# A change to a kernel

A Trainium2 kernel in raw Bass. Each change is traced through the code before it is run; then its result is given, and at the end why.

## The inputs

From the reference program:

~~~python
kernel_name = 'mk_seq_preln_d1_jaxref_r4_f59a8b'
~~~

The reference program's inputs, by name, type and shape:

~~~text
L0_attn_inputs: float32 [2, 1024, 1024]
L0_attn_conv_w: float32 [3, 1024, 768]
L0_attn_conv_b: float32 [768]
L0_attn_wq: float32 [256, 16, 64]
L0_attn_bq: float32 [16, 64]
L0_attn_wk: float32 [256, 16, 64]
L0_attn_bk: float32 [16, 64]
L0_attn_wv: float32 [256, 16, 64]
L0_attn_bv: float32 [16, 64]
L0_attn_wo: float32 [16, 64, 256]
L0_attn_bo: float32 [256]
L0_attn_proj_w: float32 [256, 1024]
L0_attn_proj_b: float32 [1024]
L0_ffn_W_base: float32 [1024, 1024]
L0_ffn_b_base: float32 [1024]
L0_ffn_lora_A: float32 [16, 8, 1024]
L0_ffn_lora_B: float32 [16, 1024, 8]
L0_ffn_router_W: float32 [16, 1024]
L0_ffn_router_b: float32 [16]
L0_ffn_domain_prior: float32 [16]
L0_ffn_active: int32 [4]
~~~

## The kernel

This version passes the check below. Parts that the changes do not touch are left out, as marked.

~~~python
import math
from contextlib import ExitStack
import concourse.bass as bass
from concourse import mybir
F32 = mybir.dt.float32
F32R = mybir.dt.float32r
I32 = mybir.dt.int32
ALU = mybir.AluOpType
ACT = mybir.ActivationFunctionType
AX_X = mybir.AxisListType.X
P = 128
N, L, DM = 2, 1024, 1024
W, H, DH = 256, 16, 64
TOK = N * L
DC = DM // P
MC = 3 * W // P
WC = W // P
LT = L // P
PAIRS = L // 2
NV = 4
EPS = 1e-5
HW_ = H * DH
GB = 2
GT = GB * P
BANK = 512
E_TOT, E_ACT, RANK = 16, 4, 8
ER = E_ACT * RANK
PRIOR_EPS = 1e-12
LORA_SCALE = 16.0 / 8.0
MASKED = -1e30
def wait(eng, sem, count):
    if isinstance(count, int) and count <= 0:
        return
    eng.wait_ge(sem, count)
class Space:
    def __init__(self, nc, ctx, prefix):
        self.nc, self.ctx, self.prefix = nc, ctx, prefix
    def sb(self, name, shape, dtype=F32):
        return self.ctx.enter_context(self.nc.sbuf_tensor(f"{self.prefix}_{name}", shape, dtype))
    def ps(self, name, shape):
        return self.ctx.enter_context(self.nc.psum_tensor(f"{self.prefix}_{name}", shape, F32))
    def sem(self, name):
        return self.ctx.enter_context(self.nc.semaphore(f"{self.prefix}_{name}"))
def three_pass(pe, out, w_hi, w_lo, x_hi, x_lo, first, last):
    pe.matmul(out, w_hi, x_hi, start=first, stop=False)
    pe.matmul(out, w_hi, x_lo, start=False, stop=False)
    return pe.matmul(out, w_lo, x_hi, start=False, stop=last)
def size_of(shape):
    return -(-4 * math.prod(shape[1:]) // 32) * 32
def place(nc, offset, tensors):
    out = []
    for name, shape, dtype in tensors:
        out.append(nc.alloc_sbuf_tensor_at(name, shape, dtype, offset=offset))
        offset += size_of(shape)
    return out
def network(nc, ident, x, conv_w, conv_b, wq, wk, wv, wo, pw, bq, bk, bv, bo, pb, w_base, b_base, lora_a, lora_b, router_w, router_b,
            prior, active, c_dram, x1, out):
    STEPS = MC * N
    ORDER = [(0, 0), (0, 1), (1, 0), (0, 2), (1, 1), (0, 3), (1, 2), (1, 3)]
    ORDER += [(st, p) for st in range(2, STEPS) for p in range(DC // 2)]
    NK = len(ORDER)
    AT = {pair: k for k, pair in enumerate(ORDER)}
    NATIVE = (0, 1, MC)
    native = [st in NATIVE for st, _ in ORDER]
    split_no = [sum(not f for f in native[:k]) for k in range(NK)]
    RR, WR = 3, 2
    LAST_USE = {0: 1, 1: MC}
    DVE_SCALES = (2, 5, LT - 1)
    U_AT = {-1: (0, 0), 0: (0, 2), 1: (0, 4), 2: (0, 6), 21: (1, 0), 22: (1, 2), 23: (1, 4), 25: (1, 6)}
    HIGH_AT = {0: (0, 0), 1: (0, 2), 2: (0, 4), 3: (0, 6), 22: (1, 0), 23: (1, 2), 24: (1, 4), 26: (1, 6)}
    LOW_AT = {3: (0, 0), 5: (0, 2), 7: (0, 4), 8: (0, 6), 26: (1, 0), 27: (1, 2), 28: (1, 4), 29: (1, 6)}
    TURN_AT = {21: 0, 22: 2, 23: 4, 25: 6}
    EVAC_AT = {AT[st, DC // 2 - 1] + 1: st for st in range(STEPS)}
    STATS_AT = {9 + j: j for j in range(LT)}
    LOAD_AT = {1 + j: j for j in range(LT)}
    QK_AT, C0_AT = 34, 36
    def unit(st, c):
        return 2 * AT[st, c // 2] + c % 2
    def act_scaled(n, j):
        return (LT - len(DVE_SCALES)) * n + sum(i not in DVE_SCALES for i in range(j + 1))
    def splits(k):
        return 0 <= k < NK and not native[k]
    NG = TOK // GT
    NP = H // 2
    NJ = NP * NG
    UN = 2 * GB
    OC = HW_ // P
    VT = GB * HW_ // BANK
    YT = GB * DM // BANK
    SC, NRM, TR, PV, OT, AO = 2, 3, 4, 5, 6, 7
    HEAD = 3
    def v_unit(g, i):
        n = i - (4 if g == 0 else 3)
        return n if g < NG and 0 <= n < VT else None
    def y_unit(g, i):
        e, n = (g - 1, 0) if i == NP - 1 else (g - 2, i + 1)
        return (e, n) if 0 <= e < NG and n < YT else None
    def vcols(n):
        return n % 2, slice(n // 2 * BANK, (n // 2 + 1) * BANK)
    def ycols(n):
        return n // 2, slice(n % 2 * BANK, (n % 2 + 1) * BANK)
    TT = TOK // P
    Z = ER + E_ACT
    WZ = Z + DM
    NB = 3
    COLS = ((0, 354), (354, 708), (708, WZ))
    OFF = (Z, 0, 0)
    OUT = tuple((lo + off - Z, hi - Z) for (lo, hi), off in zip(COLS, OFF))
    KB = 3 * ER + 2
    XS = 4
    with ExitStack() as ctx:
        sp = Space(nc, ctx, "net")
        CHUNK = size_of([P, NV, PAIRS])
        base = nc.sbuf_base
        XH, XL = base, base + DC * CHUNK
        RAW = base + 2 * DC * CHUNK
        SH = RAW + size_of([P, RR, 2, 5, P]) + 2 * size_of([P, WR, 2, NV, P]) + size_of([P, PAIRS, 2])
        WQK = size_of([P, 2, WC, HW_])
# ... lines 119 to 131 left out
        c_lo, qf, kf = place(nc, XH, (("c_lo", [P, 2, MC, GT], F32R), ("qf", [P, 2, GT], F32), ("kf", [P, 2, GT], F32)))
        pr, pT, mask, negmax, rsum, rrec, ba_c, a_raw, r_raw, act_sb, lbias, logp, lsum, stats, mv, vareps, rstd, logit, fnegmax, expl, esum, erec, alpha, az = \
            place(nc, XL, (
                ("pr", [P, 4, UN, P], F32), ("pT", [P, 2, GB, 2 * P], F32), ("mask", [P, P], F32), ("negmax", [P, 2, UN], F32),
                ("rsum", [P, 2, UN], F32), ("rrec", [P, 4, UN], F32), ("ba_c", [P, WC], F32),
                ("a_raw", [P, DC, ER], F32), ("r_raw", [P, E_ACT, DC], F32), ("act_sb", [1, E_ACT], I32), ("lbias", [P, 2, E_ACT], F32),
# ... lines 138 to 141 left out
        wv_raw, = place(nc, XH + 3 * CHUNK, (("wv_raw", [P, WC, HW_], F32),))
        vf, a_hi, a_lo, oT_hi, oT_lo = place(nc, XL + 2 * CHUNK, (
            ("vf", [P, GB, HW_], F32), ("a_hi", [P, WC, GT], F32R), ("a_lo", [P, WC, GT], F32R),
            ("oT_hi", [P, 2, GT], F32R), ("oT_lo", [P, 2, GT], F32R)))
        wo_hi, wo_lo = place(nc, XH + 4 * CHUNK, (("wo_hi", [P, OC, W], F32R), ("wo_lo", [P, OC, W], F32R)))
# ... lines 147 to 149 left out
        xr, c1_hi, azs, azsT = place(nc, XH + 6 * CHUNK, (
            ("xr", [P, GB, DM], F32), ("c1_hi", [P, MC, GT], F32R), ("azs", [P, 2, KB], F32R), ("azsT", [KB, 2, P], F32R)))
        pb_r, x1t_0, x1t_1, fxn_0 = place(nc, XL + 6 * CHUNK, (("pb_r", [P, DM], F32), ("x1t_0", [P, DM], F32), ("x1t_1", [P, DM], F32),
                                                               ("fxn_0", [P, DM], F32)))
# ... lines 154 to 169 left out
        ptp = psum[:, 3]
        op = psum[:, 4, 0:GT].rearrange("p (b t) -> p b t", b=GB)
        ap_ = psum[:, 5].rearrange("p (d t) -> p d t", d=WC)
        vy = (psum[:, 6], psum[:, 7])
# ... lines 174 to 177 left out
        names = ("power_ready", "pads_ready", "stats_done", "mv_done", "var_ready", "rstd_ready", "shift_ready", "xn_act", "xn_dve",
# ... lines 179 to 182 left out
                 "xr_loaded", "pb_loaded", "c_loaded", "bvo_done", "ba_ready", "mask0", "mask_ready", "c_hi_ready", "c_lo_ready",
                 "v_done", "v_ready", "qk_done", "qk_ready", "sc_done", "max_ready", "exp_ready", "rrec_ready", "p_ready",
                 "pT_done", "pT_ready", "o_done", "oT_hi_ready", "oT_lo_ready", "a_step", "a_hi_ready", "a_lo_ready", "xb_ready", "yy_done",
                 "x1_ready", "x1_stored",
                 "active_loaded", "az_loaded", "b_loaded", "lbias_loaded", "fw_loaded", "az_split_hi", "az_split_lo", "b_split_hi", "b_split_lo",
# ... lines 188 to 195 left out
        def turned(n, i):
            if n == 0:
                return acc[i % 4 // 2][:, 2 * (i % 2):2 * (i % 2) + 2, :]
            return acc[0 if i < 6 else 1][:, 2 * (i % 2):2 * (i % 2) + 2, :]
        def is_step(jj):
            return 0 <= jj < NJ
        @block.sync
        def _(sync):
            def load_x(n, j):
                sync.dma_start(xn[:, j], x[n, j * P:(j + 1) * P, :]).then_inc(x_loaded[j], 16)
            def load_raw(k):
                st, p = ORDER[k]
                if k >= RR:
                    if native[k - RR]:
                        sync.wait_ge(s["unit_done"], 2 * (k - RR) + 2)
                    else:
                        sync.wait_ge(s["w_lo_ready"], split_no[k - RR] + 1)
                sync.dma_start(raw[:, k % RR, :, 0:3], conv_w[st % MC, :, 2 * p:2 * p + 2]).then_inc(raw_loaded[k % RR], 16)
            def store_c(st):
                n, m = st // MC, st % MC
                sync.wait_ge(s["cy_ready"], st + 1)
                sync.dma_start(c_dram[m, :, n * L:(n + 1) * L], cy[:].rearrange("p i k -> p (i k)")).then_inc(s["c_stored"], 16)
            def load_c(g):
                sync.dma_start(c_raw[:], c_dram[:, :, GT * g:GT * (g + 1)].rearrange("m p l -> p m l")).then_inc(s["c_loaded"], 16)
# ... lines 220 to 245 left out
            def x_rows(t, g):
                return t[GT * g:GT * (g + 1), :].rearrange("(k p) d -> p k d", p=P)
            def load_tile(t):
                sync.wait_ge(s["x1_stored"], 16 * (t // GB + 1))
                sync.dma_start(x1t[t % XS][:], x1[t * P:(t + 1) * P]).then_inc(f_loaded[t % XS], 16)
            def attention_step(g, i):
                if i == 3:
# ... lines 253 to 255 left out
                    if 0 <= g - 1 < NG:
                        if g == 1:
                            sync.dma_start(pb_r[:], pb.to_broadcast([P, DM])).then_inc(s["pb_loaded"], 16)
                        wait(sync, s["x1_stored"], 16 * (g - 1))
                        sync.dma_start(xr[:], x_rows(x.rearrange("n l d -> (n l) d"), g - 1)).then_inc(s["xr_loaded"], 16)
                if i == 7 and g + 2 < NG:
# ... lines 262 to 278 left out
                if (g, i) == (7, 4):
                    sync.wait_ge(s["c_lo_ready"], 2 * (NG - 1))
                    sync.wait_ge(s["v_done"], VT * (NG - 1))
                    sync.wait_ge(s["qk_done"], NP * (NG - 1))
                    load_tile(2)
                    load_tile(3)
                if (g, i) == (8, 0):
                    sync.wait_ge(s["qk_done"], NJ)
                    sync.wait_ge(s["v_done"], VT * NG)
                    for e in range(E_ACT):
                        expert = sync.value_load(act_sb[0:1, e:e + 1], min_val=0, max_val=E_TOT - 1)
# ... lines 290 to 311 left out
        def _(pool):
            def power(n, j):
                pool.wait_ge(s["var_ready"], LT * n + j + 1)
                pool.tensor_tensor(crstd[:, j:j + 1], cvareps[:, j:j + 1], mhalf[:], ALU.pow).then_inc(s["rstd_ready"], 1)
            def mix(k):
                r = raw[:, k % RR]
                pool.wait_ge(raw_loaded[k % RR], 16 * (k // RR + 1))
                pool.tensor_tensor(r[:, :, 3], r[:, :, 1], r[:, :, 2], ALU.add).then_inc(s["sum_ready"], 1)
                pool.wait_ge(s["sum_ready"], k + 1)
                pool.tensor_tensor(r[:, :, 4], r[:, :, 3], r[:, :, 0], ALU.subtract)
                pool.tensor_tensor(r[:, :, 3], r[:, :, 3], r[:, :, 0], ALU.add).then_inc(s["mix_ready"], 1)
            def c_low(g, h):
                m = slice(3 * h, 3 * h + 3)
                pool.wait_ge(s["c_hi_ready"], 2 * (g - 1) + h + 1)
                wait(pool, s["qk_done"], NP * (g - 1))
                wait(pool, s["v_done"], VT * (g - 1))
                pool.tensor_tensor(c_lo[:, g % 2, m], c_raw[:, m], c_hi[g % 2][:, m], ALU.subtract).then_inc(s["c_lo_ready"], 1)
            def tile_power(t):
                pool.wait_ge(s["fvar_ready"], t + 1)
                pool.tensor_tensor(rstd[:, t % 2], vareps[:, t % 2], mhalf[:], ALU.pow).then_inc(s["frstd_ready"], 1)
            def attention_step(g, i):
# ... lines 333 to 336 left out
                if g + 1 < NG and i in (4, 6):
                    c_low(g + 1, (i - 4) // 2)
                if 0 <= g - 1 < NG and i in (5, 7):
                    k = (i - 5) // 2
                    if i == 5:
# ... lines 342 to 360 left out
            pool.affine_select(out=mask[:], in_=mask[:], compare_op=ALU.is_ge, fill=MASKED, base=0,
                               pattern=[[-1, P]], channel_multiplier=1).then_inc(s["mask_ready"], 1)
            for J in range((NG + 1) * NP):
                attention_step(J // NP, J % NP)
            def store(t):
                pool.wait_ge(s["y_ready"], NB * (t + 1))
                pool.dma_start(out[t * P:(t + 1) * P], y[:, t % 2]).then_inc(y_stored[t % 2], 16)
# ... lines 368 to 374 left out
        def _(act):
            def scale(n, j):
                act.wait_ge(s["shift_ready"], act_scaled(n, j))
                act.activation(xn[:, j], xn[:, j], ACT.Identity, bias=cshift[:, j:j + 1], scale=crstd[:, j:j + 1]).then_inc(s["xn_act"], 1)
            def tile_out(j):
                act.wait_ge(s["transposed"], j + 1)
                act.activation(xT[:, :, 1 + j * P:1 + (j + 1) * P], turned(0, j).rearrange("p b (c t) -> p (b c) t", t=P),
                               ACT.Copy).then_inc(s["xT_ready"], 1)
            def chunk_out(c):
                act.wait_ge(s["transposed"], LT + c + 1)
                act.wait_ge(s["unit_done"], unit(MC - 1, c) + 1)
                act.activation(xT[:, c, 1:L + 1], turned(1, c).rearrange("p b t -> p (b t)"), ACT.Copy).then_inc(s["xT_ready"], 1)
            def high_input(n, c):
                act.wait_ge(s["u_ready"], DC * n + c + 1)
                act.activation(x_hi[:, c], u[:, c], ACT.Copy).then_inc(s["x_hi_ready"], 1)
            def high_weight(k):
                r = split_no[k]
                act.wait_ge(s["mix_ready"], k + 1)
                if r >= WR:
                    earlier = [i for i in range(NK) if splits(i) and split_no[i] == r - WR][0]
                    act.wait_ge(s["unit_done"], 2 * earlier + 2)
                act.activation(w_hi[:, r % WR], raw[:, k % RR, :, 1:5], ACT.Copy).then_inc(s["w_hi_ready"], 1)
            def evacuate(st):
                if st == 0:
                    act.wait_ge(s["bias_loaded"], 16)
                act.wait_ge(s["unit_done"], unit(st, DC - 1) + 1)
                wait(act, s["c_stored"], 16 * st)
                m = st % MC
                act.activation(cy[:, :, 1], acc[st % 2][:, Q1, :], ACT.Identity, bias=cb_c[:, m:m + 1], scale=0.5).then_inc(s["p1_ready"], 1)
            def conv_slot(k):
# ... lines 405 to 411 left out
                if k in HIGH_AT:
                    n, c = HIGH_AT[k]
                    high_input(n, c)
                    high_input(n, c + 1)
                if k - 1 in STATS_AT and STATS_AT[k - 1] not in DVE_SCALES:
                    scale(1, STATS_AT[k - 1])
                if k == QK_AT:
# ... lines 419 to 424 left out
            def attention_step(g, i):
                J = NP * g + i
                jj = J - OT
                if is_step(jj):
                    act.wait_ge(s["o_done"], jj + 1)
                    wait(act, s["a_step"], jj - 1)
                    act.activation(oT_hi[:, jj % 2], op.rearrange("p b t -> p (b t)"), ACT.Copy).then_inc(s["oT_hi_ready"], 1)
                jj = J - TR
                if is_step(jj):
                    act.wait_ge(s["pT_done"], jj + 1)
                    wait(act, s["o_done"], jj - 1)
                    act.activation(pT[:, jj % 2].rearrange("p b t -> p (b t)"), ptp, ACT.Copy).then_inc(s["pT_ready"], 1)
                jj = J - SC
                if is_step(jj):
                    act.wait_ge(s["max_ready"], jj + 1)
                    wait(act, s["rrec_ready"], jj - 1)
                    for un in range(UN):
                        e = act.activation(pr[:, jj % 4, un], pr[:, jj % 4, un], ACT.Exp, bias=negmax[:, jj % 2, un:un + 1], scale=-1.0,
                                           accum_out=rsum[:, jj % 2, un:un + 1])
                    e.then_inc(s["exp_ready"], 1)
                if is_step(J):
                    act.wait_ge(s["qk_done"], J + 1)
                    wait(act, s["sc_done"], J - 1)
                    act.activation(qf[:, J % 2], qkp[:, 0], ACT.Identity, bias=bqk_c[:, 0, i:i + 1])
                    act.activation(kf[:, J % 2], qkp[:, 1], ACT.Identity, bias=bqk_c[:, 1, i:i + 1]).then_inc(s["qk_ready"], 1)
                if g + 1 < NG and i in (3, 4):
                    m = slice(3 * (i - 3), 3 * (i - 3) + 3)
                    act.wait_ge(s["c_loaded"], 16 * (g + 1))
                    act.activation(c_hi[(g + 1) % 2][:, m], c_raw[:, m], ACT.Copy).then_inc(s["c_hi_ready"], 1)
                n = v_unit(g, i)
                if n is not None:
                    k, cols = vcols(n)
                    act.wait_ge(s["v_done"], VT * g + n + 1)
                    act.activation(vf[:, k, cols], vy[n % 2], ACT.Copy).then_inc(s["v_ready"], 1)
                if i == 6 and 0 <= g - 1 < NG:
                    act.wait_ge(s["a_step"], NP * g)
                    wait(act, s["yy_done"], YT * (g - 1))
                    for d in range(WC):
                        a = act.activation(a_hi[:, d], ap_[:, d], ACT.Identity, bias=ba_c[:, d:d + 1])
                    a.then_inc(s["a_hi_ready"], 1)
                if (g, i) == (0, 4):
                    act.wait_ge(s["wo_loaded"], 16)
                    for k in range(2):
                        act.activation(wo_hi[:, 4 * k:4 * k + 4], wo_raw[:, 4 * k:4 * k + 4], ACT.Copy).then_inc(s["wo_hi_ready"], 1)
                if (g, i) in ((1, 1), (1, 2)):
                    act.wait_ge(s["pw_loaded"], 16)
                    act.activation(pw_hi[:, i - 1], pw_raw[:, i - 1], ACT.Copy).then_inc(s["pw_hi_ready"], 1)
            def high_values():
                act.wait_ge(s["wv_loaded"], 16)
                for k in range(WC):
                    act.activation(wv_hi[:, k], wv_raw[:, k], ACT.Copy).then_inc(s["wv_hi_ready"], 1)
            def high_dense(c):
                act.wait_ge(s["qk_done"], NJ)
                act.wait_ge(s["fw_loaded"], 16 * DC)
                act.activation(fw_hi[:, c, Z:WZ], fw_raw[:, c, Z:WZ], ACT.Copy).then_inc(s["fw_hi_ready"], 1)
            def tile_xT(t):
                for h in range(2):
                    act.wait_ge(s["fturned"], 2 * t + h + 1)
                    if h == 0:
                        wait(act, s["y_done"], NB * (t - 1))
                    act.activation(xT_hi[:, t % 2, 4 * h:4 * h + 4].rearrange("p c t -> p (c t)"), tp[h], ACT.Copy).then_inc(s["xT_hi_ready"], 1)
            def drain_step(J):
                if J == NJ:
                    high_dense(0)
                if J == NJ + 1:
                    high_dense(1)
                if J == NJ + 2:
                    act.wait_ge(s["az_loaded"], 32 * E_ACT)
                    act.activation(fw_hi[:, :, 0:ER], a_raw[:], ACT.Copy)
                    act.activation(fw_hi[:, :, ER:Z], r_raw[:].rearrange("p e c -> p c e"), ACT.Copy).then_inc(s["az_split_hi"], 1)
                    high_dense(2)
                    high_dense(3)
                if J == NJ + 3:
                    high_dense(4)
                    tile_xT(0)
                if J == NJ + 4:
                    high_dense(5)
                    high_dense(6)
                if J == NJ + 5:
                    high_dense(7)
                    act.wait_ge(s["logp_in"], 1)
                    act.activation(logp[:], lbias[:, 1], ACT.Ln).then_inc(s["logp_ready"], 1)
                if J == NJ + 6:
                    act.wait_ge(s["b_loaded"], 16 * (E_ACT + 1))
                    act.activation(b_hi[:], b_raw[:], ACT.Copy).then_inc(s["b_split_hi"], 1)
            for j in range(LT):
                if j not in DVE_SCALES:
                    scale(0, j)
                if j:
                    tile_out(j - 1)
            tile_out(LT - 1)
            for k in range(NK - 1):
                conv_slot(k)
            attention_step(0, 0)
            attention_step(0, 1)
            high_values()
            attention_step(0, 2)
            evacuate(STEPS - 1)
            for J in range(HEAD, NJ):
                attention_step(J // NP, J % NP)
            for J in range(NJ, NJ + NP):
                attention_step(J // NP, J % NP)
                drain_step(J)
            for t in range(TT):
                act.wait_ge(s["fmax_ready"], t + 1)
                act.activation(expl[:], logit[:], ACT.Exp, bias=fnegmax[:], accum_out=esum[:]).then_inc(s["fexp_ready"], 1)
                act.wait_ge(s["azT_done"], t + 1)
                wait(act, s["y_done"], NB * (t - 1))
                act.activation(azsT[:, t % 2], yp[1 - t % 2][0][0:KB, 0:P], ACT.Copy).then_inc(s["azsT_ready"], 1)
                if t + 1 < TT:
                    tile_xT(t + 1)
        @block.vector
        def _(dve):
            def statistics(n, j):
                k = LT * n + j
                dve.wait_ge(x_loaded[j], 16 * (n + 1))
                wait(dve, s["mv_done"], k)
                dve.bn_stats(cstats[:, 0], xn[:, j, 0:DM // 2])
                dve.bn_stats(cstats[:, 1], xn[:, j, DM // 2:DM]).then_inc(s["stats_done"], 1)
                dve.wait_ge(s["stats_done"], k + 1)
                dve.bn_aggr(cmv[:, j], cstats[:]).then_inc(s["mv_done"], 1)
                dve.wait_ge(s["mv_done"], k + 1)
                dve.tensor_scalar(cvareps[:, j:j + 1], cmv[:, j, 1:2], EPS, None, ALU.add).then_inc(s["var_ready"], 1)
            def finish(n, j):
                dve.wait_ge(s["rstd_ready"], LT * n + j + 1)
                if j in DVE_SCALES:
                    dve.tensor_scalar(xn[:, j], xn[:, j], cmv[:, j, 0:1], crstd[:, j:j + 1], ALU.subtract, ALU.mult).then_inc(s["xn_dve"], 1)
                else:
                    dve.scalar_tensor_tensor(cshift[:, j:j + 1], cmv[:, j, 0:1], -1.0, crstd[:, j:j + 1], ALU.mult, ALU.mult).then_inc(s["shift_ready"], 1)
            def transform(n, c):
                dve.wait_ge(s["xT_ready"], LT if n == 0 else LT + c + 1)
                d01, d23 = (xT[:, c, a:a + L].rearrange("p (i b) -> p b i", b=2) for a in (0, 2))
                dve.tensor_tensor(u[:, c, 0:2], d01, d23, ALU.subtract)
                dve.tensor_tensor(u[:, c, 2], xT[:, c, 1:L + 1:2], xT[:, c, 2:L + 2:2], ALU.add)
                dve.tensor_tensor(u[:, c, 3], xT[:, c, 2:L + 2:2], xT[:, c, 1:L + 1:2], ALU.subtract).then_inc(s["u_ready"], 1)
            def pads(c):
                dve.wait_ge(s["unit_done"], unit(MC - 1, c + 1) + 1)
                dve.memset(xT[:, c:c + 2, 0:1], 0.0)
                dve.memset(xT[:, c:c + 2, L + 1:L + 2], 0.0).then_inc(s["pads_ready"], 1)
                dve.wait_ge(s["pads_ready"], 2 + c // 2)
            def low_input(n, c):
                dve.wait_ge(s["x_hi_ready"], DC * n + c + 1)
                dve.wait_ge(s["unit_done"], unit(LAST_USE[n], c) + 1)
                dve.tensor_tensor(x_lo[:, c], u[:, c], x_hi[:, c], ALU.subtract).then_inc(s["x_lo_ready"], 1)
            def low_weight(k):
                r = split_no[k]
                dve.wait_ge(s["w_hi_ready"], r + 1)
                dve.tensor_tensor(w_lo[:, r % WR], raw[:, k % RR, :, 1:5], w_hi[:, r % WR], ALU.subtract).then_inc(s["w_lo_ready"], 1)
            def outputs(st):
                a = acc[st % 2]
                dve.wait_ge(s["p1_ready"], st + 1)
                dve.scalar_tensor_tensor(cy[:, :, 0], a[:, Q2, :], 0.5, cy[:, :, 1], ALU.mult, ALU.add)
                dve.scalar_tensor_tensor(cy[:, :, 1], a[:, Q2, :], -0.5, cy[:, :, 1], ALU.mult, ALU.add).then_inc(s["mixed"], 1)
                dve.wait_ge(s["mixed"], st + 1)
                dve.tensor_tensor(cy[:, :, 0], a[:, Q0, :], cy[:, :, 0], ALU.add)
                dve.tensor_tensor(cy[:, :, 1], cy[:, :, 1], a[:, Q3, :], ALU.subtract).then_inc(s["cy_ready"], 1)
# ... lines 581 to 599 left out
                if k == QK_AT + 1:
                    for i in range(2):
                        dve.wait_ge(s["qk_w_hi_ready"], i + 1)
                        dve.tensor_tensor(wqk_lo[:, i], wqk_raw[:, i], wqk_hi[:, i], ALU.subtract).then_inc(s["qk_w_lo_ready"], 1)
            def attention_step(g, i):
                J = NP * g + i
                jj = J - NRM
                if is_step(jj):
                    dve.wait_ge(s["exp_ready"], jj + 1)
                    wait(dve, s["p_ready"], jj - 3)
                    dve.reciprocal(rrec[:, jj % 4], rsum[:, jj % 2]).then_inc(s["rrec_ready"], 1)
                jj = J - SC
                if is_step(jj):
                    dve.wait_ge(s["sc_done"], jj + 1)
                    wait(dve, s["pT_done"], jj - 3)
                    for un in range(UN):
                        b, h = un // 2, un % 2
                        m = dve.tensor_tensor_reduce(out=pr[:, jj % 4, un], in0=scp[:, h, b * P:(b + 1) * P], in1=mask[:], scale=-DH ** -0.5,
                                                     scalar=-MASKED, op0=ALU.add, op1=ALU.min, accum_out=negmax[:, jj % 2, un:un + 1])
                    m.then_inc(s["max_ready"], 1)
                jj = J - OT
                if is_step(jj):
                    dve.wait_ge(s["oT_hi_ready"], jj + 1)
                    dve.tensor_tensor(oT_lo[:, jj % 2], op.rearrange("p b t -> p (b t)"), oT_hi[:, jj % 2], ALU.subtract).then_inc(s["oT_lo_ready"], 1)
                if i == 6 and 0 <= g - 1 < NG:
                    dve.wait_ge(s["a_hi_ready"], g)
                    for d in range(WC):
                        a = dve.scalar_tensor_tensor(a_lo[:, d], ap_[:, d], ba_c[:, d:d + 1], a_hi[:, d], ALU.add, ALU.subtract)
                    a.then_inc(s["a_lo_ready"], 1)
                yu = y_unit(g, i)
                if yu:
                    e, n = yu
                    dve.wait_ge(s["yy_done"], YT * e + n + 1)
                    if n % 2 == 0:
                        dve.wait_ge(s["xb_ready"], GB * e + n // 2 + 1)
                    k, cols = ycols(n)
                    dve.tensor_tensor(xr[:, k, cols], vy[n % 2], xr[:, k, cols], ALU.add).then_inc(s["x1_ready"], 1)
                if (g, i) == (0, 6):
                    dve.wait_ge(s["bvo_done"], 1)
                    dve.tensor_tensor(ba_c[:], ap_[:, 0, 0:WC], bo_c[:], ALU.add).then_inc(s["ba_ready"], 1)
                    for k in range(2):
                        dve.wait_ge(s["wo_hi_ready"], k + 1)
                        dve.tensor_tensor(wo_lo[:, 4 * k:4 * k + 4], wo_raw[:, 4 * k:4 * k + 4], wo_hi[:, 4 * k:4 * k + 4], ALU.subtract).then_inc(s["wo_lo_ready"], 1)
                if (g, i) in ((1, 2), (1, 3)):
                    dve.wait_ge(s["pw_hi_ready"], i - 1)
                    dve.tensor_tensor(pw_lo[:, i - 2], pw_raw[:, i - 2], pw_hi[:, i - 2], ALU.subtract).then_inc(s["pw_lo_ready"], 1)
            def tile_statistics(t):
                par = t % 2
                dve.wait_ge(f_loaded[t % XS], 16 * (t // XS + 1))
                wait(dve, s["fmv_done"], t - 1)
                dve.bn_stats(stats[:, par, 0], x1t[t % XS][:, 0:DM // 2])
                dve.bn_stats(stats[:, par, 1], x1t[t % XS][:, DM // 2:DM]).then_inc(s["fstats_done"], 1)
            def variance(t):
                par = t % 2
                dve.wait_ge(s["fstats_done"], t + 1)
                dve.bn_aggr(mv[:, par], stats[:, par]).then_inc(s["fmv_done"], 1)
                dve.wait_ge(s["fmv_done"], t + 1)
                dve.tensor_scalar(vareps[:, par], mv[:, par, 1:2], EPS, None, ALU.add).then_inc(s["fvar_ready"], 1)
            def tile_scale(t):
                par = t % 2
                dve.wait_ge(s["frstd_ready"], t + 1)
                wait(dve, s["fturned"], 2 * (t - 1))
                if t == 1:
                    dve.wait_ge(s["pT_done"], NJ)
                dve.tensor_scalar(fxn[par][:], x1t[t % XS][:], mv[:, par, 0:1], rstd[:, par], ALU.subtract, ALU.mult).then_inc(s["fxn_ready"], 1)
            def low_xT(t):
                for h in range(2):
                    dve.wait_ge(s["xT_hi_ready"], 2 * t + h + 1)
                    dve.tensor_tensor(xT_lo[:, t % 2, 4 * h:4 * h + 4].rearrange("p c t -> p (c t)"), tp[h],
                                      xT_hi[:, t % 2, 4 * h:4 * h + 4].rearrange("p c t -> p (c t)"), ALU.subtract).then_inc(s["xT_lo_ready"], 1)
            def gate(t):
                par = t % 2
                zp = yp[par][0]
                dve.wait_ge(s["z_done"], t + 1)
                wait(dve, s["fexp_ready"], t)
                dve.tensor_tensor(logit[:], zp[:, ER:Z], lsum[:], ALU.add).then_inc(s["logit_ready"], 1)
                if t + 1 < TT:
                    variance(t + 1)
                dve.wait_ge(s["logit_ready"], t + 1)
                dve.tensor_reduce(fnegmax[:], logit[:], AX_X, ALU.max, negate=True).then_inc(s["fmax_ready"], 1)
                dve.wait_ge(s["fexp_ready"], t + 1)
                dve.reciprocal(erec[:], esum[:]).then_inc(s["rec_ready"], 1)
# ... lines 682 to 686 left out
                dve.wait_ge(s["az_ready"], t + 1)
                wait(dve, s["azT_done"], t - 1)
                dve.tensor_copy(azs[:, par, 0:ER], az[:]).then_inc(s["azs_hi_ready"], 1)
                dve.tensor_copy(azs[:, par, 2 * ER:3 * ER], az[:])
                dve.wait_ge(s["azs_hi_ready"], t + 1)
                dve.tensor_tensor(azs[:, par, ER:2 * ER], az[:], azs[:, par, 0:ER], ALU.subtract).then_inc(s["azs_ready"], 1)
            def tile_outputs(t, b):
                dve.wait_ge(s["y_done"], NB * t + b + 1)
                if b == 0:
                    wait(dve, y_stored[t % 2], 16 * (t // 2))
                lo, hi = OUT[b]
                dve.tensor_tensor(y[:, t % 2, lo:hi], yp[t % 2][b][:, OFF[b]:OFF[b] + hi - lo], x1t[t % XS][:, lo:hi], ALU.add).then_inc(s["y_ready"], 1)
            def low_dense(c):
                dve.wait_ge(s["fw_hi_ready"], c + 1)
                dve.tensor_tensor(fw_lo[:, c, Z:WZ], fw_raw[:, c, Z:WZ], fw_hi[:, c, Z:WZ], ALU.subtract).then_inc(s["fw_lo_ready"], 1)
            def drain_step(J):
                if J == NJ - 16:
                    tile_statistics(0)
                if J == NJ - 15:
                    variance(0)
                if J == NJ - 13:
                    tile_scale(0)
                    dve.memset(azs[:, :, 3 * ER:KB].bitcast(F32), 1.0).then_inc(s["ones_ready"], 1)
                    dve.wait_ge(s["lbias_loaded"], 32 * E_ACT)
                    dve.tensor_scalar(lbias[:, 1], lbias[:, 1], PRIOR_EPS, None, ALU.add).then_inc(s["logp_in"], 1)
                if J == NJ:
                    low_dense(0)
                if J == NJ + 1:
                    low_dense(1)
                if J == NJ + 2:
                    dve.wait_ge(s["az_split_hi"], 1)
                    dve.tensor_tensor(fw_lo[:, :, 0:ER], a_raw[:], fw_hi[:, :, 0:ER], ALU.subtract)
                    dve.tensor_tensor(fw_lo[:, :, ER:Z], r_raw[:].rearrange("p e c -> p c e"), fw_hi[:, :, ER:Z], ALU.subtract).then_inc(s["az_split_lo"], 1)
                    low_dense(2)
                    low_dense(3)
                if J == NJ + 3:
                    low_dense(4)
                    low_xT(0)
                if J == NJ + 4:
                    low_dense(5)
                    low_dense(6)
                if J == NJ + 5:
                    low_dense(7)
                    dve.wait_ge(s["logp_ready"], 1)
                    dve.tensor_tensor(lsum[:], logp[:], lbias[:, 0], ALU.add).then_inc(s["lsum_ready"], 1)
                if J == NJ + 6:
                    dve.wait_ge(s["b_split_hi"], 1)
                    dve.tensor_tensor(b_lo[:], b_raw[:], b_hi[:], ALU.subtract).then_inc(s["b_split_lo"], 1)
            dve.memset(xT[:, :, 0:1], 0.0)
            dve.memset(xT[:, :, L + 1:L + 2], 0.0).then_inc(s["pads_ready"], 1)
            for j in range(LT):
                statistics(0, j)
                if j:
                    finish(0, j - 1)
            finish(0, LT - 1)
            dve.wait_ge(s["pads_ready"], 1)
            for k in range(-1, NK - 1):
                conv_slot(k)
                if k == NK - 4:
                    dve.wait_ge(s["unit_done"], unit(STEPS - 1, 1) + 1)
                    dve.wait_ge(s["c0_hi_ready"], 1)
                    dve.tensor_tensor(c_lo[:, 0], c_raw[:], c0_hi[:], ALU.subtract).then_inc(s["c0_lo_ready"], 1)
            for k in range(WC):
                dve.wait_ge(s["wv_hi_ready"], k + 1)
                dve.tensor_tensor(wv_lo[:, k], wv_raw[:, k], wv_hi[:, k], ALU.subtract).then_inc(s["wv_lo_ready"], 1)
            dve.wait_ge(s["mask_ready"], 1)
            for J in range(HEAD):
# ... lines 754 to 774 left out
        def _(pe):
            def normalised(n, j):
                wait(pe, s["xn_dve"], LT * n + j + 1 - act_scaled(n, j))
                pe.wait_ge(s["xn_act"], act_scaled(n, j))
            def transpose_tile(j):
                normalised(0, j)
                wait(pe, s["xT_ready"], j - 3)
                for c in range(DC):
                    t = pe.transpose(turned(0, j)[:, c // 4, (c % 4) * P:(c % 4 + 1) * P], xn[:, j, c * P:(c + 1) * P], ident[:])
                t.then_inc(s["transposed"], 1)
            def transpose_chunk(c):
                if c in (0, 6):
                    pe.wait_ge(s["cy_ready"], MC - 1 if c == 0 else MC)
                if c == 0:
                    normalised(1, LT - 1)
                if 2 <= c < 6:
                    pe.wait_ge(s["xT_ready"], LT + c - 1)
                for j in range(LT):
                    t = pe.transpose(turned(1, c)[:, j // 4, (j % 4) * P:(j % 4 + 1) * P], xn[:, j, c * P:(c + 1) * P], ident[:])
                t.then_inc(s["transposed"], 1)
            def native_unit(k, st, c):
                n = st // MC
                pe.wait_ge(s["u_ready"], DC * n + c + 1)
                for v in range(NV):
                    mm = pe.matmul(acc[st % 2][:, v, :], raw[:, k % RR, c % 2, 1 + v], u[:, c, v], start=c == 0, stop=c == DC - 1)
                mm.then_inc(s["unit_done"], 1)
            def split_unit(k, st, c):
                if st - 1 in NATIVE and st not in NATIVE:
                    pe.wait_ge(s["x_lo_ready"], DC * (st // MC) + c + 1)
                r = split_no[k]
                for v in range(NV):
                    mm = three_pass(pe, acc[st % 2][:, v, :], w_hi[:, r % WR, c % 2, v], w_lo[:, r % WR, c % 2, v],
                                    x_hi[:, c, v], x_lo[:, c, v], c == 0, c == DC - 1)
                mm.then_inc(s["unit_done"], 1)
            def conv_slot(k):
                st, p = ORDER[k]
# ... lines 811 to 813 left out
                if p == 0:
                    wait(pe, s["cy_ready"], st - 1)
                    if st in (MC, MC + 1):
                        pe.wait_ge(s["xT_ready"], LT + (6 if st == MC else DC))
                if native[k]:
                    pe.wait_ge(s["mix_ready"], k + 1)
                    native_unit(k, st, 2 * p)
                    native_unit(k, st, 2 * p + 1)
                else:
                    pe.wait_ge(s["w_lo_ready"], split_no[k] + 1)
                    split_unit(k, st, 2 * p)
# ... lines 825 to 827 left out
            def setup_bias():
                pe.wait_ge(s["wo_loaded"], 16)
                for d in range(WC):
                    for c in range(OC):
                        mm = pe.matmul(ap_[:, 0, d:d + 1], wo_raw[:, c, d * P:(d + 1) * P], bv_c[:, c:c + 1], start=(c == 0), stop=(c == OC - 1))
                mm.then_inc(s["bvo_done"], 1)
            def values(g, n):
                if g == 0 and n == 0:
                    pe.wait_ge(s["cy_ready"], STEPS)
                    pe.wait_ge(s["wv_lo_ready"], WC)
                if n >= 2:
                    pe.wait_ge(s["v_ready"], VT * g + n - 1)
                elif g == 1:
                    pe.wait_ge(s["v_ready"], n + 3)
                elif g >= 2:
                    pe.wait_ge(s["x1_ready"], YT * (g - 2) + n + 3)
                k, cols = vcols(n)
                t = slice(k * P, (k + 1) * P)
                for c in range(WC):
                    mm = three_pass(pe, vy[n % 2], c_hi[g % 2][:, 2 * WC + c, t], c_lo[:, g % 2, 2 * WC + c, t],
                                    wv_hi[:, c, cols], wv_lo[:, c, cols], c == 0, c == WC - 1)
                mm.then_inc(s["v_done"], 1)
            def projection(e, n):
                if n == 0:
                    if e == 0:
                        pe.wait_ge(s["pw_lo_ready"], WC)
                    pe.wait_ge(s["a_lo_ready"], e + 1)
                if n >= 2:
                    pe.wait_ge(s["x1_ready"], YT * e + n - 1)
                elif e + 1 < NG:
                    pe.wait_ge(s["v_ready"], VT * (e + 1) + n + 3)
                else:
                    pe.wait_ge(s["x1_ready"], YT * (e - 1) + n + 3)
                k, cols = ycols(n)
                t = slice(k * P, (k + 1) * P)
                for c in range(WC):
                    mm = three_pass(pe, vy[n % 2], a_hi[:, c, t], a_lo[:, c, t], pw_hi[:, c, cols], pw_lo[:, c, cols], c == 0, c == WC - 1)
                mm.then_inc(s["yy_done"], 1)
            def attention_step(g, i):
                J = NP * g + i
                jj = J - SC
                if is_step(jj):
                    pe.wait_ge(s["qk_ready"], jj + 1)
                    wait(pe, s["max_ready"], jj)
                    for b in range(GB):
                        t = slice(b * P, (b + 1) * P)
                        for h in range(2):
                            e = slice(h * DH, (h + 1) * DH)
                            mm = pe.matmul(scp[:, h, t], qf[e, jj % 2, t], kf[e, jj % 2, t], start=True, stop=True)
                    mm.then_inc(s["sc_done"], 1)
                jj = J - TR
                if is_step(jj):
                    pe.wait_ge(s["p_ready"], jj + 1)
                    wait(pe, s["pT_ready"], jj)
                    for un in range(UN):
                        mm = pe.transpose(ptp[:, un * P:(un + 1) * P], pr[:, jj % 4, un], ident[:])
                    mm.then_inc(s["pT_done"], 1)
                if is_step(J):
                    if J == 0:
                        pe.wait_ge(s["cy_ready"], STEPS - 1)
                        pe.wait_ge(s["qk_w_lo_ready"], 2)
                        pe.wait_ge(s["c0_lo_ready"], 1)
                    elif i == 0:
                        pe.wait_ge(s["c_lo_ready"], 2 * g)
                    wait(pe, s["qk_ready"], J)
                    for k in range(2):
                        for c in range(WC):
                            mm = three_pass(pe, qkp[:, k], wqk_hi[:, k, c, i * P:(i + 1) * P], wqk_lo[:, k, c, i * P:(i + 1) * P],
                                            c_hi[g % 2][:, WC * k + c], c_lo[:, g % 2, WC * k + c], c == 0, c == WC - 1)
                    mm.then_inc(s["qk_done"], 1)
                n = v_unit(g, i)
                if n is not None:
                    values(g, n)
                yu = y_unit(g, i)
                if yu:
                    projection(*yu)
                if (g, i) == (0, 5):
                    setup_bias()
                jj = J - PV
                if is_step(jj):
                    j = jj % NP
                    pe.wait_ge(s["pT_ready"], jj + 1)
                    wait(pe, s["oT_lo_ready"], jj)
                    if j in (0, NP // 2):
                        pe.wait_ge(s["v_ready"], VT * (jj // NP) + (2 if j == 0 else VT))
                    for b in range(GB):
                        for h in range(2):
                            mm = pe.matmul(op[h * DH:(h + 1) * DH, b], vf[:, b, j * P + h * DH:j * P + (h + 1) * DH],
                                           pT[:, jj % 2, b, h * P:(h + 1) * P], start=True, stop=True)
                    mm.then_inc(s["o_done"], 1)
                jj = J - AO
                if is_step(jj):
                    j = jj % NP
                    if jj == 0:
                        pe.wait_ge(s["ba_ready"], 1)
                        pe.wait_ge(s["wo_lo_ready"], 2)
                    elif j == 0:
                        pe.wait_ge(s["a_lo_ready"], jj // NP)
                    pe.wait_ge(s["oT_lo_ready"], jj + 1)
                    for d in range(WC):
                        o = ap_[:, d]
                        col = slice(d * P, (d + 1) * P)
                        pe.matmul(o, wo_hi[:, j, col], oT_hi[:, jj % 2], start=j == 0 and d == 0, stop=False, skip_group_check=True)
                        pe.matmul(o, wo_hi[:, j, col], oT_lo[:, jj % 2], start=False, stop=False, skip_group_check=True)
                        mm = pe.matmul(o, wo_lo[:, j, col], oT_hi[:, jj % 2], start=False, stop=j == NP - 1, skip_group_check=True)
                    mm.then_inc(s["a_step"], 1)
            def tile_transposes(t):
                pe.wait_ge(s["fxn_ready"], t + 1)
                for h in range(2):
                    if t == 0:
                        pe.wait_ge(s["qk_ready" if h == 0 else "x1_ready"], NJ if h == 0 else YT * (NG - 1))
                    if t == 1 and h == 1:
                        pe.wait_ge(s["x1_ready"], YT * NG)
                    wait(pe, s["xT_lo_ready"], 2 * (t - 1) + h + 1)
                    for c in range(4 * h, 4 * h + 4):
                        tr = pe.transpose(tp[h][:, (c % 4) * P:(c % 4 + 1) * P], fxn[t % 2][:, c * P:(c + 1) * P], ident[:])
                    tr.then_inc(s["fturned"], 1)
            def dense(t, b):
                lo, hi = COLS[b]
                if b == 0:
                    pe.wait_ge(s["xT_lo_ready"], 2 * (t + 1))
                    wait(pe, s["y_ready"], NB * (t - 1))
                if t == 0 and b == 0:
                    pe.wait_ge(s["max_ready"], NJ)
                    pe.wait_ge(s["az_split_lo"], 1)
                if t == 0 and b == 2:
                    pe.wait_ge(s["oT_lo_ready"], NJ)
                if t == 1 and b == 0:
                    pe.wait_ge(s["x1_ready"], YT * NG)
                    pe.wait_ge(s["pT_ready"], NJ)
                for c in range(DC):
                    if t == 0 and b == 0:
                        pe.wait_ge(s["fw_lo_ready"], c + 1)
                    mm = three_pass(pe, yp[t % 2][b][:, 0:hi - lo], xT_hi[:, t % 2, c], xT_lo[:, t % 2, c],
                                    fw_hi[:, c, lo:hi], fw_lo[:, c, lo:hi], c == 0, b == 0 and c == DC - 1)
                if b == 0:
                    mm.then_inc(s["z_done"], 1)
            for j in range(LT):
                transpose_tile(j)
# ... lines 967 to 978 left out
            for t in range(TT):
# ... lines 980 to 982 left out
                if t == 0:
                    pe.wait_ge(s["ones_ready"], 1)
                    pe.wait_ge(s["b_stacked"], 16 * 5)
                    pe.wait_ge(s["a_lo_ready"], NG)
                pe.wait_ge(s["azs_ready"], t + 1)
                wait(pe, s["y_ready"], NB * t)
                pe.transpose(yp[1 - t % 2][0][0:KB, 0:P], azs[:, t % 2].bitcast(F32), ident[:]).then_inc(s["azT_done"], 1)
                if t + 1 < TT:
# ... lines 991 to 993 left out
                for b in range(NB):
                    lo, hi = OUT[b]
                    pe.matmul(yp[t % 2][b][:, OFF[b]:OFF[b] + hi - lo], azsT[:, t % 2], b_stack[:, lo:hi], start=False, stop=True,
                              skip_group_check=b == 0).then_inc(s["y_done"], 1)
def program(nc, x, conv_w, conv_b, wq, wk, wv, wo, pw, bq, bk, bv, bo, pb, w_base, b_base, lora_a, lora_b, router_w, router_b,
            prior, active, c_dram, x1_dram, out):
    with nc.sbuf_tensor("ident", [P, P], F32) as ident:
        with nc.semaphore("ident_zero") as ident_zero, nc.semaphore("ident_ready") as ident_ready, nc.Block() as block:
            @block.gpsimd
            def _(pool):
                pool.memset(ident[:], 0.0).then_inc(ident_zero, 1)
                pool.wait_ge(ident_zero, 1)
                pool.affine_select(out=ident[:], in_=ident[:], compare_op=ALU.not_equal, fill=1.0, base=0,
                                   pattern=[[-1, P]], channel_multiplier=1).then_inc(ident_ready, 1)
                pool.wait_ge(ident_ready, 1)
# ... lines 1009 to 1011 left out
def kernel(**inputs):
# ... lines 1013 to 1036 left out
    for name, a in laid_out.items():
        a = np.ascontiguousarray(a)
        arrays[f"in_{name}"] = a
        args.append(nc.dram_tensor(f"in_{name}", a.shape, mybir.dt.from_np(a.dtype), kind="ExternalInput").ap())
    c_dram = nc.dram_tensor("c_scratch", (MC, P, TOK), F32, kind="Internal").ap()
    x1_dram = nc.dram_tensor("x1_scratch", (N, L, DM), F32, kind="Internal").ap()
    out = nc.dram_tensor("out_0", (N, L, DM), F32, kind="ExternalOutput").ap()
# ... lines 1044 to 1046 left out
~~~

## The check

Each version is built for the chip and then run in the instruction-level simulator with its race detector on. The run must end, and the outputs must be finite and agree with the reference within bounds. A version can fail by a data race, a semaphore race, a deadlock, NaN or inf, wrong values, a read of memory that it has not written, or a refusal by the build. The simulator fills memory that was never written with NaN and refuses most reads of bytes that still belong to an earlier tile.

## Change 1, to the kernel above

~~~diff
--- before.py
+++ after.py
@@ -87,10 +87,10 @@
     OC = HW_ // P
     VT = GB * HW_ // BANK
     YT = GB * DM // BANK
-    SC, NRM, TR, PV, OT, AO = 2, 3, 4, 5, 6, 7
+    SC, NRM, TR, PV, OT, AO = 2, 3, 4, 5, 5, 6
     HEAD = 3
     def v_unit(g, i):
-        n = i - (4 if g == 0 else 3)
+        n = i - 3
         return n if g < NG and 0 <= n < VT else None
     def y_unit(g, i):
         e, n = (g - 1, 0) if i == NP - 1 else (g - 2, i + 1)
@@ -456,7 +456,7 @@
                     k, cols = vcols(n)
                     act.wait_ge(s["v_done"], VT * g + n + 1)
                     act.activation(vf[:, k, cols], vy[n % 2], ACT.Copy).then_inc(s["v_ready"], 1)
-                if i == 6 and 0 <= g - 1 < NG:
+                if i == 5 and 0 <= g - 1 < NG:
                     act.wait_ge(s["a_step"], NP * g)
                     wait(act, s["yy_done"], YT * (g - 1))
                     for d in range(WC):
@@ -500,8 +500,8 @@
                 if J == NJ + 4:
                     high_dense(5)
                     high_dense(6)
+                    high_dense(7)
                 if J == NJ + 5:
-                    high_dense(7)
                     act.wait_ge(s["logp_in"], 1)
                     act.activation(logp[:], lbias[:, 1], ACT.Ln).then_inc(s["logp_ready"], 1)
                 if J == NJ + 6:
@@ -621,7 +621,7 @@
                 if is_step(jj):
                     dve.wait_ge(s["oT_hi_ready"], jj + 1)
                     dve.tensor_tensor(oT_lo[:, jj % 2], op.rearrange("p b t -> p (b t)"), oT_hi[:, jj % 2], ALU.subtract).then_inc(s["oT_lo_ready"], 1)
-                if i == 6 and 0 <= g - 1 < NG:
+                if i == 5 and 0 <= g - 1 < NG:
                     dve.wait_ge(s["a_hi_ready"], g)
                     for d in range(WC):
                         a = dve.scalar_tensor_tensor(a_lo[:, d], ap_[:, d], ba_c[:, d:d + 1], a_hi[:, d], ALU.add, ALU.subtract)
@@ -725,8 +725,8 @@
                 if J == NJ + 4:
                     low_dense(5)
                     low_dense(6)
+                    low_dense(7)
                 if J == NJ + 5:
-                    low_dense(7)
                     dve.wait_ge(s["logp_ready"], 1)
                     dve.tensor_tensor(lsum[:], logp[:], lbias[:, 0], ALU.add).then_inc(s["lsum_ready"], 1)
                 if J == NJ + 6:
@@ -875,6 +875,18 @@
                             e = slice(h * DH, (h + 1) * DH)
                             mm = pe.matmul(scp[:, h, t], qf[e, jj % 2, t], kf[e, jj % 2, t], start=True, stop=True)
                     mm.then_inc(s["sc_done"], 1)
+                jj = J - PV
+                if is_step(jj):
+                    j = jj % NP
+                    pe.wait_ge(s["pT_ready"], jj + 1)
+                    wait(pe, s["oT_lo_ready"], jj)
+                    if j in (0, NP // 2):
+                        pe.wait_ge(s["v_ready"], VT * (jj // NP) + (2 if j == 0 else VT))
+                    for b in range(GB):
+                        for h in range(2):
+                            mm = pe.matmul(op[h * DH:(h + 1) * DH, b], vf[:, b, j * P + h * DH:j * P + (h + 1) * DH],
+                                           pT[:, jj % 2, b, h * P:(h + 1) * P], start=True, stop=True)
+                    mm.then_inc(s["o_done"], 1)
                 jj = J - TR
                 if is_step(jj):
                     pe.wait_ge(s["p_ready"], jj + 1)
@@ -903,18 +915,6 @@
                     projection(*yu)
                 if (g, i) == (0, 5):
                     setup_bias()
-                jj = J - PV
-                if is_step(jj):
-                    j = jj % NP
-                    pe.wait_ge(s["pT_ready"], jj + 1)
-                    wait(pe, s["oT_lo_ready"], jj)
-                    if j in (0, NP // 2):
-                        pe.wait_ge(s["v_ready"], VT * (jj // NP) + (2 if j == 0 else VT))
-                    for b in range(GB):
-                        for h in range(2):
-                            mm = pe.matmul(op[h * DH:(h + 1) * DH, b], vf[:, b, j * P + h * DH:j * P + (h + 1) * DH],
-                                           pT[:, jj % 2, b, h * P:(h + 1) * P], start=True, stop=True)
-                    mm.then_inc(s["o_done"], 1)
                 jj = J - AO
                 if is_step(jj):
                     j = jj % NP
~~~

### Trace

1. The diff, hunk by hunk.
 - Constants: OT goes 6→5 and AO 7→6. `v_unit` loses its special case for g=0, so values run at i=3..6 for every g (vy banks 6/7, vf).
 - ACT `a_hi` and DVE `a_lo` move from i==6 to i==5 (ap_ bank 5, a_step, a_hi_ready, a_lo_ready).
 - `high_dense(7)` and `low_dense(7)` move from NJ+5 to NJ+4 (fw_hi, fw_lo).
 - PE: the PV block moves, with its pT_ready, oT_lo_ready and v_ready waits, from after projection/setup_bias to just after SC (op bank 4, o_done).

2. PE order in step J is now SC(J-2), PV(J-5), TR(J-4), QK(J), values, projection, bias, AO(J-6). Can PV block? It waits `pT_ready, jj+1`=J-4, which ACT gives in step J-1 (TR of J-5). `oT_lo_ready, jj`=J-5 comes from DVE step J-1 (OT of J-6). Both lie one step back.

3. PV and v_ready. At J=5, jj=0 needs v_ready 2. Values n=0,1 now run at J=3,4 and ACT copies them there, giving 2. With the old `i - 4` the second would come in step 5, behind PV on PE, a cycle; the `i - 3` edit removes it. J=9 needs 4: n=3 is at J=6. J=13 needs 6: n=0,1 of g=1 are at J=11,12. The last group, J=61, needs 30: 28+2 after J=60.

4. Does values(0,0) at J=3 meet live conv data? Bank 6 belongs to the last conv stage, but `pe.wait_ge(s["cy_ready"], STEPS)` precedes it, and wv_lo is waited too. ACT evacuates stage 11 after step 2. The DVE `outputs(STEPS-1)` call is in left-out lines. DVE step 3 needs only sc_done 2, which PE issues in step 3 before values, so a call on either side of DVE step 3 gives no cycle. vf is written after v_done, hence after all conv matmuls.

5. Is vf overwritten under a reader? Group g+1, n=0 is copied at J=8g+11, after ACT waited o_done 8g+7 in that step; pairs 0..3 of g are past.

6. ACT OT(J-5) waits `o_done, jj+1`, which PE gives in step J before TR, QK or AO. Its `a_step, jj-1`=J-6 counts AO(J-7), PE step J-1; the slot jj%2 was last read by AO(jj-2), so the count is exact. ACT then waits pT_done for TR(J-4), and `o_done, jj-1` guards pT against PV(jj-2). op bank 4: the next PV waits oT_lo_ready, and the DVE read follows oT_hi_ready, so ACT, DVE and PE take turns.

7. AO(0) is now at J=6 and waits ba_ready and wo_lo_ready from DVE step 6. DVE gets there through SC(4), needing sc_done 5 (PE step 6, first), and OT(1), needing oT_hi_ready 2, hence o_done 2 (PE step 6 PV, before AO). bvo_done is from J=5; wo_hi is from ACT (0,4). Had PV stayed near AO, it would still precede it. No cycle.

8. The a_hi move. At (g,5), J=8g+5, ACT waits a_step 8g; AO(8g-1) is exactly step J. For g=1: J=13, AO(7), count 8. For g=8: J=69, AO(63), count 64. AO needs oT_lo_ready 8g, from DVE step J-1. DVE does max for J-2 before `a_hi_ready`, so ACT is not held. The next group's AO(8g) at 8g+6 waits `a_lo_ready, jj // NP`=g, from DVE step 8g+5. a_hi's old readers, projections of g-2, end at (g,2), and yy_done 4(g-1) is waited. Projection(g-1,0) at (g,7), for g < NG, needs v_ready 4g+3, given at (g,5).

9. high_dense(7): fw placement is left out. Could it overlap vf or pT? Before, ACT at NJ+5 had waited o_done NJ and a_step NJ-2; now at NJ+4, OT has jj=NJ-1, so it has the same two counts. DVE has oT_hi_ready NJ in both versions. fw_hi_ready still counts 5,6,7 in order. PE's drain position is left out, but fw_lo_ready 8 now arrives no later in DVE's order and before the new wait on AO(63), so a dense wait ahead of that AO can be met.

10. Bank 5: setup_bias (J=5) is read by DVE before ba_ready, and AO(0) waits for it. values/projection hand-offs on banks 6/7 keep their v_ready and x1_ready counts; for g=1, n=0 needs v_ready 3, from J=5.

11. Nothing found breaks an order or closes a cycle. The riskiest access is AO(8g) restarting bank 5 right after the earlier a_hi/a_lo reads, closed by `pe.wait_ge(s["a_lo_ready"], jj // NP)`. The remaining doubt lies in left-out drain and placement lines. The forecast is a pass.

Verdict before the run: it passes the check (chance of passing: 88 in 100).

### Result

The version passed the check. It also gave the right result on a Trainium2 chip.

## Why change 1 passed

A near version deadlocked:

~~~text
DeadlockException: Deadlock detected!
simulate(): machine quiescent with 33 timeline(s) still parked — deadlock:
  core 0 I-1420: parked on SemWait { wait: SyncWait { sync_type: semaphore, id: 172, ant_name: Some("net_o_done"), wait_mode: sem_ge_imm, wait_value: Some(1), wait_reg: None }, receive_overhead_ns: 8 }
  core 0 I-313: parked on SemWait { wait: SyncWait { sync_type: semaphore, id: 160, ant_name: Some("net_c_lo_ready"), wait_mode: sem_ge_imm, wait_value: Some(2), wait_reg: None }, receive_overhead_ns: 0 }
[cut]
~~~

From that version to this one:

~~~diff
--- before.py
+++ after.py
@@ -91,5 +91,5 @@
     HEAD = 3
     def v_unit(g, i):
-        n = i - (4 if g == 0 else 3)
+        n = i - 3
         return n if g < NG and 0 <= n < VT else None
     def y_unit(g, i):
@@ -501,6 +501,6 @@
                     high_dense(5)
                     high_dense(6)
+                    high_dense(7)
                 if J == NJ + 5:
-                    high_dense(7)
                     act.wait_ge(s["logp_in"], 1)
                     act.activation(logp[:], lbias[:, 1], ACT.Ln).then_inc(s["logp_ready"], 1)
@@ -726,6 +726,6 @@
                     low_dense(5)
                     low_dense(6)
+                    low_dense(7)
                 if J == NJ + 5:
-                    low_dense(7)
                     dve.wait_ge(s["logp_ready"], 1)
                     dve.tensor_tensor(lsum[:], logp[:], lbias[:, 0], ALU.add).then_inc(s["lsum_ready"], 1)
~~~

The tightest place is the first PV on the PE queue. At J=5 (`PV`=5, jj=0) it waits `pe.wait_ge(s["v_ready"], VT * (jj // NP) + (2 if j == 0 else VT))`, that is 2, and it now stands ahead of that step's `values(g, n)`. With `n = i - 3`, values n=0 and 1 are issued at J=3 and 4, and ACT copies each in the same step, so 2 is reached before step 5.

The near version kept `n = i - (4 if g == 0 else 3)`. There n=1 falls at J=5, behind the PV that needs it. PE holds at `v_ready` 2, and ACT in step 5 first waits `o_done` 1 (`OT`=5, jj=0), ahead of any copy of n=1. The message prints I-1420 parked on `net_o_done` with wait value 1, which fits exactly. The PE wait itself is not printed, the list being cut. I-313 on `net_c_lo_ready` 2 is likely a follower, its engine unnamed.

The rule comes from the code: a queue cannot reach an instruction behind its own unmet wait, so every instruction of that queue on which the awaited count depends must stand before the wait. The `high_dense(7)` and `low_dense(7)` moves were not tested by that run, which does not contain them and stopped long before the drain steps.

The trace in hindsight. The forecast was right. Step 3 decided it: it found that "With the old `i - 4` the second would come in step 5, behind PV on PE, a cycle", which is the near version's deadlock, and counted 2, 4, 6 and 30 correctly. One detail is false: step 4 says that DVE step 3 "needs only sc_done 2", but with `NRM`=3 it first waits `exp_ready` 1 (jj=0). ACT gives that in its step 2, before `evacuate(STEPS - 1)`, so the step's conclusion of no cycle stands. Step 4 left the place of `outputs(STEPS-1)` open and step 9 the placement of the `fw` tensors and PE's drain order; the pass settles these for the checker, and the right result on the chip agrees. Step 11 named the restart of bank 5 as the riskiest access; its closing line holds, but the near run shows the first PV's `v_ready` wait to be the tighter place.

To carry over. When a block with a semaphore wait is moved earlier within a step of an in-order queue, work out for its first trip in which step each awaited increment is issued, and whether any producer on the same queue now stands behind the wait, special first-group offsets included.
